# A change to a kernel

A Trainium2 kernel in raw Bass for eight cores. Each change is traced through the code before it is run; then its result is given, and at the end why.

## The inputs

From the reference program:

~~~python
kernel_name = 'mk_seq_postln_d2_jaxref_r4_9bd314'
~~~

The reference program's inputs, by name, type and shape, before any split over the cores:

~~~text
L0_attn_x: float32 [16, 512, 256]
L0_attn_w_qkv: float32 [256, 3072]
L0_attn_w_out: float32 [1024, 256]
L0_ffn_theta: float32 [256, 256]
L0_ffn_phi: float32 [256, 256]
L0_ffn_theta_noise: float32 [256, 256]
L0_ffn_phi_noise: float32 [256, 256]
L1_attn_wq: float32 [256, 256]
L1_attn_wk: float32 [256, 256]
L1_attn_wv: float32 [256, 256]
L1_attn_wgq: float32 [256, 128]
L1_attn_wgk: float32 [256, 128]
L1_attn_wgv: float32 [256, 128]
L1_attn_r_out_w: float32 [128, 256]
L1_attn_gate_local_w: float32 [16, 16]
L1_attn_gate_remote_w: float32 [16, 16]
L1_attn_w_out: float32 [256, 256]
L1_ffn_w_gate: float32 [704, 256]
L1_ffn_w_up: float32 [704, 256]
L1_ffn_w_down: float32 [256, 704]
~~~

## The kernel

This version passes the check below. Parts that the changes do not touch are left out, as marked.

~~~python
from contextlib import ExitStack
import numpy as np
from concourse import mybir
FP32 = mybir.dt.float32
FP32R = mybir.dt.float32r
BF16 = mybir.dt.bfloat16
ACT = mybir.ActivationFunctionType
ALU = mybir.AluOpType
AX = mybir.AxisListType
P = 128
D = 256
DC = D // P
W = 64
SEQ = 512
GT = 256
GROUPS = SEQ // GT
TILES = GT // P
BLOCKS = GT // W
QUAD = 4
HEADS = 16
PAIRS = HEADS // 2
NEG = -3.0e38
MASK_STEPS = 12
EPS = 1e-5
class At:
    def __init__(self, n):
        self.n = n
        self.g = n % GROUPS
        self.b = n % 2
    def after(self, per, k):
        return self.n * per + k
    def next(self):
        return At(self.n + 1)
    def prev(self):
        return At(self.n - 1)
def split_product(nc, out, terms, first=True, last=True):
    for n, ((lh, ll), (rh, rl)) in enumerate(terms):
        nc.tensor.matmul(out, lh, rh, start=(first and n == 0), stop=False)
# ... lines 39 to 44 stand in the diff
def wait_alone(engine, semaphore, value, passed):
    engine.wait_ge(semaphore, value)
    engine.sem_inc(passed, 1)
def ahead(at, j, k, end):
    if j + k < BLOCKS:
        return at, j + k
    return None if end else (at.next(), j + k - BLOCKS)
def behind(at, j, k):
    if j >= k:
        return at, j - k
    return None if at.n == 0 else (at.prev(), j - k + BLOCKS)
def tile_behind(at, j, k):
    block = behind(at, j, k)
    return (block[0], block[1] // 2) if block and block[1] % 2 else None
def block(stage, k, *args):
    def run(at, j, end):
        of = ahead(at, j, k, end) if k >= 0 else behind(at, j, -k)
        if of:
            stage(*of, *args)
    return run
def tile(stage, k):
    def run(at, j, end):
        of = tile_behind(at, j, -k)
        if of:
            stage(*of)
    return run
def group(stage, k, *args):
    def run(at, j, end):
        if k == 0:
            stage(at, *args)
        elif not end:
            stage(at.next(), *args)
    return run
def only(n, stage, *args):
    def run(at, j, end):
        if at.n == n:
            stage(*args)
    return run
def emit_blocks(groups, schedule):
    for n in range(groups):
        for j in range(BLOCKS):
            for run in schedule[j]:
                run(At(n), j, n == groups - 1)
def emit_steps(stages, count, first, last):
    for i in range(first, last + 1):
        for stage, k in stages:
            if 0 <= i + k < count:
                stage(At(i + k))
class Weights:
    pass
def build_identity(nc, ident):
    zeroed = nc.alloc_semaphore("ident_zeroed")
    with nc.Block() as block:
        @block.gpsimd
        def _(pool):
            nc.gpsimd.memset(ident[:], 0.0).then_inc(zeroed, 1)
            pool.wait_ge(zeroed, 1)
            nc.gpsimd.affine_select(ident[:], ident[:], pattern=[[-1, P]], compare_op=ALU.not_equal,
                                    fill=1.0, base=0, channel_multiplier=1)
# ... lines 104 to 110 left out
        for kind, at, own in ((0, 0, True), (1, W, True), (2, 0, True), (0, W, False), (1, 0, False)):
# ... lines 112 to 128 left out
def key_window(KT, c, g, j, rows=slice(0, P)):
    own = (g * BLOCKS + j) * W
    if (g, j) == (0, 0):
        return KT[rows, c, 0:2 * W]
    if j % 2:
        return KT[rows, c, own - W:own + W]
    both = KT[rows, c, own - W:own + W].rearrange("p (b k) -> p b k", b=2)
    return both[:, ::-1, :]
def half(h):
    return slice(h * W, (h + 1) * W)
def phase_attention0(nc, ident, X, x, masks, w_qkv, w_out, region, overlay, others, phases, ffn):
    DH = 64
    INNER = HEADS * DH
    IC = INNER // P
    assert IC == PAIRS
    GROUPS_ALL = len(X)
    BLOCKS_ALL = GROUPS_ALL * BLOCKS
    x_v = x.rearrange("(n t p) d -> n p t d", t=TILES, p=P)
    with ExitStack() as ctx:
        def sb(name, shape, dt=FP32, at=ctx):
            return at.enter_context(nc.sbuf_tensor("a_" + name, shape, dt))
        def bank(name):
            return ctx.enter_context(nc.psum_tensor("a_" + name, [P, 512], FP32))
        def sem(name):
            return nc.alloc_semaphore("a_" + name)
        Wq, Wo = region.projections, region.output
        with ExitStack() as early:
            staged = [sb(f"staged{i}", [P, DC, INNER], at=early) for i in range(3)]
            staged_o = sb("staged_o", [P, IC, D], at=early)
        AO = [sb("att_h", [P, IC, P], FP32R), sb("att_l", [P, IC, P], FP32R)]
        E = [[sb(f"probs{b}{k}", [P, QUAD, 2 * W]) for k in range(2)] for b in range(2)]
        Sm = [sb(f"scores{k}", [P, QUAD, 2 * W]) for k in range(2)]
        PT = [sb(f"probsT{k}", [P, QUAD, 2 * W]) for k in range(2)]
        QT = [sb(f"q{g}", [P, PAIRS, GT]) for g in (1, 0)][::-1]
        Vs = sb("v_shifted", [P, GROUPS * TILES, INNER])
        mhalf = sb("minus_half", [P, 1])
        xT = [sb("xT_h", [P, DC, GT], FP32R), sb("xT_l", [P, DC, GT], FP32R)]
        KT = sb("kT", [P, IC, SEQ])
        Va = sb("v", [P, GROUPS * TILES, INNER])
        negmax = sb("negmax", [P, 2, QUAD])
        sums = sb("sums", [P, 2, 2, QUAD])
        inv = sb("inv", [P, 2, 2, QUAD])
        stats = sb("stats", [P, 6])
        mv = sb("mean_var", [P, 2])
        rstd = sb("rstd", [P, 2])
        PIECES = [(i, first * INNER // 4, last * INNER // 4)
                  for i, first, last in ((0, 0, 1), (0, 1, 2), (0, 2, 4), (1, 0, 2), (1, 2, 4), (2, 0, 2), (2, 2, 4))]
        parts = [tuple(w[:, :, first:last] for w in (staged[i], Wq[i][0], Wq[i][1])) for i, first, last in PIECES]
        O_PARTS = len(parts)
        parts += [tuple(w[:, half * IC // 2:(half + 1) * IC // 2, :] for w in (staged_o, Wo[0], Wo[1])) for half in range(2)]
        w_v = w_qkv.rearrange("(c p) n -> p c n", p=P)
        o_v = w_out.rearrange("(c p) n -> p c n", p=P)
        sources = [w_v[:, :, i * INNER + first:i * INNER + last] for i, first, last in PIECES]
        sources += [o_v[:, half * IC // 2:(half + 1) * IC // 2, :] for half in range(2)]
        def pieces_used(kind, n):
            i = "qkv".index(kind)
            end = (n % 2 + 1) * INNER // 2 if kind == "v" else (n + 1) * INNER // 4
            return next(k + 1 for k, (of, first, last) in enumerate(PIECES) if of == i and end <= last)
        scoreB = [bank(f"score{k}") for k in range(2)]
        transB = [bank(f"trans{k}") for k in range(2)]
        fillB = [bank(f"fill{k}") for k in range(2)]
# ... lines 190 to 195 stand in the diff
        free = QT[0][:].rearrange("p c t -> p (c t)")
        squares = [free[:, t * 2 * D:(t + 1) * 2 * D] for t in range(TILES)]
        sq_sum = [free[:, 2 * TILES * D + n * TILES * D:2 * TILES * D + (n + 1) * TILES * D].rearrange("p (t d) -> p t d", t=TILES) for n in PHASED]
        FFN_DVE = {(0, 0, 0): (phases.angles,), (0, 0, 1): (phases.turns_off, 0), (0, 1, 0): (phases.turns_off, 1),
                   (0, 1, 1): (phases.turns_off, 2), (0, 2, 0): (phases.within_half_turn,), (0, 3, 0): (ffn.scales, 0),
                   (1, 0, 0): (ffn.scales, 1), (1, 0, 1): (ffn.rounds, 0, 0), (1, 1, 0): (ffn.rounds, 0, 1),
                   (1, 2, 0): (ffn.rounds, 0, 2), (1, 3, 0): (ffn.rounds, 0, 3), (2, 0, 0): (ffn.scales, 2),
                   (2, 0, 1): (ffn.rounds, 1, 0), (2, 1, 0): (ffn.rounds, 1, 1), (2, 2, 0): (ffn.rounds, 1, 2),
                   (2, 2, 1): (phases.lows,), (2, 3, 0): (ffn.rounds, 1, 3), (3, 0, 1): (ffn.rounds, 2, 0), (3, 1, 0): (ffn.rounds, 2, 1),
                   (3, 2, 1): (phases.residual, At(0), sq_sum[0])}
        FFN_POOL = {(0, 3): (ffn.over_scale, 0), (1, 1): (ffn.over_scale, 1), (2, 1): (ffn.times_scale, 0),
                    (2, 3): (ffn.over_scale, 2), (3, 0): (ffn.times_scale, 1)}
        FFN_ACT = {(1, 0): (0, 0), (1, 2): (0, 1), (2, 0): (1, 0), (2, 2): (1, 1), (3, 0): (2, 0), (3, 2): (2, 1)}
        def mixed_heads(k):
            return resB[k][:, 0:MIXED].rearrange("p (u q) -> p u q", u=QUAD)
        x_loaded = [sem(f"x_loaded{n}") for n in range(GROUPS_ALL)]
        w_loaded = [sem(f"w_loaded{i}") for i in range(len(parts))]
        w_high, w_low = sem("w_high"), sem("w_low")
        mask_step = sem("mask_step")
        xT_done = sem("xT_done")
        xh_done = sem("xh_done")
        xl_done = sem("xl_done")
        q_proj, k_proj, v_proj = sem("q_proj"), sem("k_proj"), sem("v_proj")
        q_out = sem("q_out")
        k_out, v_out = sem("k_out"), sem("v_out")
        vs_top, vs_bottom = sem("vs_top"), sem("vs_bottom")
        scored = sem("scored")
        masked = sem("masked")
        expd = sem("expd")
        inverted = sem("inverted")
        normed = sem("normed")
        transposed = sem("transposed")
        pT_out = sem("pT_out")
        mixed = sem("mixed")
        ah_out = sem("ah_out")
        al_out = sem("al_out")
        projected = sem("projected")
        added = sem("added")
        stated = sem("stated")
        aggregated = sem("aggregated")
        stats_seen = sem("stats_seen")
        varied = sem("varied")
        rooted = sem("rooted")
        finished = sem("finished")
        phases.noise, phases.turns = [Va[:, TILES + i, :].rearrange("p (c n) -> p c n", c=DC) for i in range(2)]
        FIRST, LAST = At(0), At(GROUPS_ALL - 1)
        FILL = [[("x", 0)], [("q", 0), ("q", 1), ("q", 2)], [("q", 3), ("k", 0)], [("k", 1), ("k", 2)],
                [("k", 3)], [("v", 0), ("v", 1)], [("v", 2)], [("v", 3)]]
        ORDER = [job for jobs in FILL for job in jobs]
        EVACUATED = {"x": (xl_done, 1), "q": (q_out, 4), "k": (k_out, 4), "v": (v_out, 4)}
        def fill_bank(at, kind, n):
            return fillB[(at.g * len(ORDER) + ORDER.index((kind, n))) % 2]
        with nc.Block() as block:
            @block.sync
            def _(sp):
                def shift(at):
                    t0 = at.g * TILES
                    sp.wait_ge(v_out, at.after(4, 4))
                    wait_earlier(sp, mixed, at.after(8, -8))
# ... lines 255 to 260 left out
                for i, (to, _, _) in enumerate(parts):
# ... lines 262 to 275 left out
            def _(pool):
# ... lines 277 to 292 left out
                for n in range(GROUPS_ALL):
                    for j in range(BLOCKS):
# ... lines 295 to 311 left out
            def _(act):
# ... lines 313 to 342 left out
                def body():
                    for n in range(GROUPS_ALL):
                        at, g = At(n), n % GROUPS
                        end = n == LAST.n
                        for j in range(BLOCKS):
                            after = ahead(at, j, 1, end)
                            if after:
                                exps(*after, 0)
                            if end and j in PHASE_BLOCK:
# ... lines 352 to 361 left out
                            if not end:
# ... lines 363 to 372 left out
                            if not end:
                                for job in FILL[2 * j + 1]:
                                    fill(at.next(), *job)
                                if n == 0 and j == BLOCKS - 1:
                                    phases.sines(act)
                                if n == LAST.n - 1 and j == BLOCKS - 2:
                                    act.wait_ge(q_proj, 4 * GROUPS_ALL)
                                    phases.highs(act)
                            else:
# ... lines 382 to 387 left out
                                if j == BLOCKS - 2:
# ... lines 389 to 393 left out
            def _(dve):
                def maximum(at, j, k, first=False):
                    dve.wait_ge(scored, at.after(8, 2 * j + k + 1))
                    if not first:
                        dve.wait_ge(expd, at.after(8, 2 * j + k - 1))
                    masked_lowest(nc, Sm[k], negmax[:, k, :], scoreB[k], masks, at.g, j).then_inc(masked, 1)
# ... lines 400 to 428 left out
                for k in range(2):
                    maximum(FIRST, 0, k, first=True)
# ... lines 431 to 453 left out
                def body():
                    for n in range(GROUPS_ALL):
                        at, g = At(n), n % GROUPS
                        end = n == LAST.n
                        for j in range(BLOCKS):
                            t = j // 2
                            if n == 0 and j == 1:
                                others.vector(dve)
                            if not end:
                                for job in FILL[2 * j]:
                                    fill(at.next(), *job)
                            elif j in PHASE_BLOCK:
                                m = At(PHASE_BLOCK[j])
                                phases.low(dve, m, phase_bank[m.n, 0], xT)
                            for k in range(2):
                                after = ahead(at, j, 1, end)
                                if after:
                                    inverse(*after, k)
                                after = ahead(at, j, 2, end)
                                if after:
                                    maximum(*after, k)
                            before = tile_behind(at, j, 1)
                            if before:
                                statistics(*before)
                            for k in range(2):
                                dve.wait_ge(ah_out, at.after(8, 2 * j + k + 1))
                                cols = slice((j % 2) * W, (j % 2) * W + W)
                                nc.vector.tensor_tensor(AO[1][:, 4 * k:4 * k + 4, cols], mixed_heads(k),
                                                        AO[0][:, 4 * k:4 * k + 4, cols].bitcast(FP32),
                                                        ALU.subtract).then_inc(al_out, 1)
                            if n == LAST.n and j == BLOCKS - 1:
                                phases.residual(dve, At(1), sq_sum[1])
                            if not end:
                                for job in FILL[2 * j + 1]:
                                    fill(at.next(), *job)
                            elif j in PHASE_BLOCK:
                                m = At(PHASE_BLOCK[j])
                                for u in range(TILES):
                                    phases.sums(dve, m, u, squares, sq_sum[m.n])
                            ffn_work(n, j, 0)
                            if j % 2:
                                dve.wait_ge(projected, at.after(2, t + 1))
                                nc.vector.tensor_tensor(X[n][:, t, :], outB, X[n][:, t, :], ALU.add).then_inc(added, 1)
                            if before:
                                normalise(*before)
                            ffn_work(n, j, 1)
                body()
            @block.tensor
            def _(pe):
                def fill(at, kind, n, first=False):
                    b = fill_bank(at, kind, n)
                    i = ORDER.index((kind, n))
                    if i >= 2:
                        before, m = ORDER[i - 2]
                        freed, per = EVACUATED[before]
                        pe.wait_ge(freed, at.after(per, m + 1))
                    elif not first:
                        before, m = ORDER[i - 2]
# ... lines 512 to 523 stand in the diff
                    if first and i:
                        pe.wait_ge(w_low, pieces_used(kind, n))
                    if kind in "qk":
                        for h in range(2):
                            f = (2 * n + h) * P
                            last = split_product(nc, b[:, h * GT:(h + 1) * GT],
                                                 [([w[:, c, f:f + P] for w in Wq["qk".index(kind)]], [v[:, c, :] for v in xT])
                                                  for c in range(DC)])
                        last.then_inc(q_proj if kind == "q" else k_proj, 1)
                    if kind == "v":
                        t, half = divmod(n, 2)
                        f = half * 512
                        split_product(nc, b[:], [([v[:, c, t * P:(t + 1) * P] for v in xT],
                                                  [w[:, c, f:f + 512] for w in Wq[2]]) for c in range(DC)]).then_inc(v_proj, 1)
                def scores(at, j, first=False):
                    if j == 0:
                        pe.wait_ge(q_out, at.after(4, 4))
                        pe.wait_ge(k_out, at.after(4, 4))
                    if not first:
                        pe.wait_ge(masked, at.after(8, 2 * j))
                    for u in range(QUAD):
                        for k in range(2):
                            c = QUAD * k + u
                            for h in range(2):
                                last = nc.tensor.matmul(scoreB[k][half(h ^ k), u * P:(u + 1) * P],
                                                        QT[at.g][half(h), c, j * W:(j + 1) * W],
                                                        key_window(KT, c, at.g, j, half(h)), start=True, stop=True)
                            if u == QUAD - 1:
                                last.then_inc(scored, 1)
                for kind, n in ORDER:
                    if (kind, n) == ("v", 0):
                        scores(FIRST, 0, first=True)
                    fill(FIRST, kind, n, first=True)
                scores(FIRST, 1)
                def body():
                    for n in range(GROUPS_ALL):
                        at, g = At(n), n % GROUPS
                        end = n == LAST.n
# ... lines 562 to 567 stand in the diff
                                ins.then_inc(transposed, 1)
                            if not end:
                                for job in FILL[2 * j]:
                                    fill(at.next(), *job)
                            elif j in PHASE_BLOCK:
                                m = At(PHASE_BLOCK[j])
                                if m.n == 0:
                                    pe.wait_ge(v_out, 4 * GROUPS_ALL)
                                else:
                                    pe.wait_ge(phases.squared, m.after(TILES, -1))
                                phases.transposes(pe, m, phase_bank[m.n, 0])
                            after = ahead(at, j, 2, end)
# ... lines 580 to 585 stand in the diff
                            values = (Va if j % 2 else Vs)[:, g * TILES + t, :]
                            for k in range(2):
                                pe.wait_ge(pT_out, at.after(8, 2 * j + k + 1))
                                wait_earlier(pe, al_out, at.after(8, 2 * j + k - 1))
                                if j % 2 == 0 and k == 0:
                                    wait_earlier(pe, added, at.after(2, t))
                                for u in range(QUAD):
                                    c = QUAD * k + u
                                    for h in range(2):
                                        head = slice(h * W, (h + 1) * W)
                                        ins = nc.tensor.matmul(resB[k][head, u * W:(u + 1) * W],
                                                               values[:, c * P + h * W:c * P + (h + 1) * W],
                                                               PT[k][:, u, half(h ^ k)], start=True, stop=True)
                                ins.then_inc(mixed, 1)
                            if not end:
                                for job in FILL[2 * j + 1]:
                                    fill(at.next(), *job)
                            elif j in PHASE_BLOCK:
                                m = At(PHASE_BLOCK[j])
                                wait_earlier(pe, phases.squared, m.after(TILES, 0))
                                for u in range(TILES):
                                    phases.product(pe, m, u, phase_bank[m.n, 1 + u], xT)
                            if j % 2:
# ... lines 609 to 614 stand in the diff
                                                         for c in range(k * QUAD, (k + 1) * QUAD)], first=k == 0, last=k == 1)
                                ins.then_inc(projected, 1)
                body()
def phases_layer(nc, keep, ident, X, theta, phi, theta_noise, phi_noise):
    def sb(name, shape, dt=FP32):
        return keep.enter_context(nc.sbuf_tensor("b_" + name, shape, dt))
    def sem(name):
        return nc.alloc_semaphore("b_" + name)
    layer = Weights()
    stats, mv = [[sb(f"{name}{b}", [P, TILES, n]) for b in range(2)] for name, n in (("stats", 6), ("mean_var", 2))]
    rstd, offset = [[sb(f"{name}{b}", [P, TILES]) for b in range(2)] for name in ("rstd", "offset")]
    mhalf, mone = sb("minus_half", [P, TILES]), sb("minus_one", [P, TILES])
    loaded, step, sined = sem("angles_loaded"), sem("angle_step"), sem("sined")
    weights_low = sem("weights_low")
    xT_done, multiplied = sem("xT_done"), sem("multiplied")
    xh_done, squared, sized, finished = sem("xh_done"), sem("squared"), sem("sized"), sem("finished")
    xl_done, summed, added, stated = sem("xl_done"), sem("summed"), sem("added"), sem("stated")
    aggregated, varied = sem("aggregated"), sem("varied")
    stats_seen = sem("stats_seen")
    set_up, root_step, rooted = sem("set_up"), sem("root_step"), sem("rooted")
    angle = layer.angle = sb("angle", [P, DC, 2 * D])
    def weights(region):
        layer.parts = [region.enter_context(nc.sbuf_tensor(f"b_w_{part}", [P, DC, 2 * D], FP32R)) for part in "hl"]
    def sync(sp):
        for to, half, src in ((layer.angle, 0, theta), (layer.angle, 1, phi), (layer.noise, 0, theta_noise), (layer.noise, 1, phi_noise)):
            sp.dma_start(to[:, :, half * D:(half + 1) * D],
                         src.rearrange("(c p) n -> p c n", p=P)).then_inc(loaded, 16)
    C1 = 6.28125
    C2 = float(np.float32(np.float16(2 * np.pi - C1)))
    C3 = float(2 * np.pi - C1 - C2)
    ROUND = 1.5 * 2.0 ** 23
    def angles(dve):
        angle, noise, turns = layer.angle, layer.noise, layer.turns
        dve.wait_ge(loaded, 64)
        nc.vector.tensor_tensor(angle[:], angle[:], noise[:], ALU.add).then_inc(step, 1)
        dve.wait_ge(step, 1)
        nc.vector.tensor_scalar(turns[:, :, 0:D], angle[:, :, 0:D], 1 / (2 * np.pi), 0.25, ALU.mult, ALU.add)
        nc.vector.tensor_scalar(turns[:, :, D:2 * D], angle[:, :, D:2 * D], 1 / (2 * np.pi), None, ALU.mult).then_inc(step, 1)
        dve.wait_ge(step, 2)
        nc.vector.tensor_scalar(turns[:], turns[:], ROUND, ROUND, ALU.add, ALU.subtract).then_inc(step, 1)
    def turns_off(dve, i):
        dve.wait_ge(step, 3 + i)
        nc.vector.scalar_tensor_tensor(layer.angle[:], layer.turns[:], -(C1, C2, C3)[i], layer.angle[:],
                                       ALU.mult, ALU.add).then_inc(step, 1)
    def within_half_turn(dve):
        angle = layer.angle
        dve.wait_ge(step, 6)
        nc.vector.tensor_scalar(angle[:, :, 0:D], angle[:, :, 0:D], np.pi / 2, None, ALU.add).then_inc(step, 1)
        dve.wait_ge(step, 7)
        nc.vector.tensor_scalar(angle[:], angle[:], 3.1415925, -3.1415925, ALU.min, ALU.max).then_inc(step, 1)
    def sines(act):
        act.wait_ge(step, 8)
        nc.scalar.activation(layer.angle[:], layer.angle[:], ACT.Sin).then_inc(sined, 1)
    def highs(act):
        act.wait_ge(sined, 1)
        nc.scalar.copy(layer.parts[0][:], layer.angle[:]).then_inc(sined, 1)
    def lows(dve):
        dve.wait_ge(sined, 2)
        nc.vector.tensor_tensor(layer.parts[1][:], layer.angle[:], layer.parts[0][:].bitcast(FP32),
                                ALU.subtract).then_inc(weights_low, 1)
    def transposes(pe, at, bank):
        for t in range(TILES):
            for c in range(DC):
                last = nc.tensor.transpose(bank[:, c * GT + t * P:c * GT + t * P + P], X[at.n][:, t, c * P:(c + 1) * P], ident[:])
        last.then_inc(xT_done, 1)
    def high(act, at, bank, xT, again=False):
# ... lines 681 to 748 left out
def attention1_constants(nc, keep):
# ... lines 750 to 764 left out
    def late(region):
        weights.head_v = region.enter_context(nc.sbuf_tensor("c_head_v", [P, LP, CH, DH1], FP32))
        weights.latent_masks = region.enter_context(nc.sbuf_tensor("c_lat_masks", [P, GROUPS * TILES, LAT], FP32))
        weights.pooled_xT = region.enter_context(nc.sbuf_tensor("c_pooled_xT", [P, DC, 2, LAT], FP32))
    def lay_gates(region):
        weights.gates = region.enter_context(nc.sbuf_tensor("c_w_gates", [P, 2, DC, CH, DH1], FP32))
# ... lines 771 to 814 left out
def attention1_weights(nc, constants, wq, wk, wv, wgq, wgk, wgv, r_out_w, gate_local_w, gate_remote_w, w_out):
# ... lines 816 to 820 left out
    def projections(region):
        weights.projections = [region.enter_context(nc.sbuf_tensor(f"c_w_{part}", [P, DC, NW], FP32R)) for part in "hl"]
    def output(region):
        weights.output = [region.enter_context(nc.sbuf_tensor(f"c_wout_{part}", [P, DC, D], FP32R)) for part in "hl"]
    def used_as_loaded(region):
        weights.latent = region.enter_context(nc.sbuf_tensor("c_w_latent", [P, DC, 2 * P], FP32))
        weights.remote = region.enter_context(nc.sbuf_tensor("c_w_remote", [P, D], FP32))
    def staging(region):
        weights.staged = region.enter_context(nc.sbuf_tensor("c_stage", [P, DC, NW], FP32))
        weights.staged_o = region.enter_context(nc.sbuf_tensor("c_stage_o", [P, DC, D], FP32))
    def sync(sp):
        chunks = "(c p) n -> p c n"
        for src, at in ((wq, 0), (wk, D), (wv, 2 * D), (wgq, 3 * D)):
# ... lines 834 to 858 left out
def phase_attention1(nc, ident, X, masks, w, split, phases, ffn, inputs):
    GROUPS_ALL = len(X)
    GL = GT // POOLED
    with ExitStack() as ctx:
# ... lines 863 to 896 left out
        E = [[sb(f"probs{b}{k}", [P, QUAD, 2 * W]) for k in range(2)] for b in range(BLOCKS)]
        negmax = sb("negmax", [P, 2, QUAD])
        sums = sb("sums", [P, BLOCKS, 2, QUAD])
        inv = sb("inv", [P, BLOCKS, 2, QUAD])
# ... lines 901 to 906 left out
        scoreB = [bank(f"score{k}") for k in range(2)]
# ... lines 908 to 917 left out
        COUNT = {kind: sum(k == kind for k, _ in ORDER) for kind, _ in ORDER}
# ... lines 919 to 947 left out
        al_out = sem("al_out")
# ... lines 949 to 956 left out
        FIRST, LAST = At(0), At(GROUPS_ALL - 1)
# ... lines 958 to 971 left out
        sq_sum = [E[BLOCKS - 1][k][:].rearrange("p u k -> p (u k)").rearrange("p (t d) -> p t d", t=TILES) for k in range(2)]
# ... lines 973 to 975 left out
        with nc.Block() as engines:
            @engines.sync
            def _(sp):
# ... lines 979 to 989 left out
            def _(pool):
# ... lines 991 to 1044 left out
            def _(act):
# ... lines 1046 to 1106 left out
                def after_first(stage):
                    return lambda at, j, end: stage(at, j, end) if at.n else None
                def weight_jobs(last):
                    def run(at, j, end):
                        if end == last:
# ... lines 1112 to 1128 left out
                for k in range(2):
                    probs_out(LAST, BLOCKS - 1, k)
# ... lines 1131 to 1137 left out
            def _(dve):
                def mask_scores(at, j, k, first=False):
                    dve.wait_ge(scored, at.after(8, 2 * j + k + 1))
                    if not first:
                        dve.wait_ge(expd, at.after(8, 2 * j + k - 1))
                    masked_lowest(nc, Sm[k], negmax[:, k, :], scoreB[k], masks, at.g, j).then_inc(masked, 1)
# ... lines 1144 to 1207 left out
                def attention_low(at, t):
                    dve.wait_ge(ah_out, at.after(2, t + 1))
                    nc.vector.tensor_tensor(AO[1][:], gated[2][:], AO[0][:].bitcast(FP32), ALU.subtract).then_inc(al_out, 1)
# ... lines 1211 to 1249 left out
                for k in range(2):
                    mask_scores(FIRST, 0, k, first=True)
# ... lines 1252 to 1261 left out
                def weight_lows(last):
                    def run(at, j, end):
                        if end == last:
# ... lines 1265 to 1274 left out
                def input_scales():
                    def run(at, j, end):
# ... lines 1277 to 1318 left out
            def _(pe):
# ... lines 1320 to 1322 left out
                def fill(at, kind, n):
# ... lines 1324 to 1338 left out
                    if kind == "x":
                        if at.n:
                            pe.wait_ge(phases.finished, at.n + 1)
                        for t in range(TILES):
                            for c in range(DC):
                                last = nc.tensor.transpose(b[:, c * GT + t * P:c * GT + t * P + P],
                                                           X[at.n][:, t, c * P:(c + 1) * P], ident[:])
                    if kind == "q":
                        pe.wait_ge(xl_done, at.after(1, 1))
                    if kind in "qk":
                        for c in range(DC):
                            last = project(b[:, c * GT:(c + 1) * GT], (0 if kind == "q" else D) + c * P)
                    if kind == "v":
                        for t in range(TILES):
                            last = split_product(nc, b[:, t * D:(t + 1) * D],
                                                 [([v[:, c, t * P:(t + 1) * P] for v in xT],
                                                   [w[:, c, 2 * D:3 * D] for w in Wp]) for c in range(DC)])
                    if kind == "l":
                        pe.wait_ge(pooled, at.after(2, 2))
                        project(b[:, 0:GT], 3 * D)
                        for c in range(DC):
                            nc.tensor.matmul(b[:, GT:GT + LAT], Wg[:, c, 0:P], xpT[:, c, 0, :], start=(c == 0), stop=(c == DC - 1))
                        for c in range(DC):
                            last = nc.tensor.matmul(b[:, GT + LAT:GT + LAT + P], xpT[:, c].rearrange("p a l -> p (a l)"),
                                                    Wg[:, c, P:2 * P], start=(c == 0), stop=(c == DC - 1))
                    if kind == "g":
                        pe.wait_ge(q_out, at.after(1, 1))
                        for c in range(DC):
                            last = nc.tensor.matmul(b[:, c * GT:(c + 1) * GT], gates[:, n, c].rearrange("p h d -> p (h d)"),
                                                    QT[:, c, :], start=True, stop=True)
                    if kind == "s":
                        pe.wait_ge(gkv_out, at.after(1, 1))
                        last = nc.tensor.matmul(b[:], GQ[:, n * P:(n + 1) * P], GK[:].rearrange("p h l -> p (h l)"),
                                                start=True, stop=True)
                    if kind == "t":
                        pe.wait_ge(lnormed, at.after(2, n + 1))
                        pairs = lE[n][:].rearrange("p (u a) l -> p u (a l)", a=2)
                        for u in range(LP):
                            last = nc.tensor.transpose(b[:, u * P:(u + 1) * P], pairs[:, u, :], ident[:])
                    if kind == "m":
                        pe.wait_ge(lPT_out, at.after(2, 2))
                        for u in range(LP):
                            last = nc.tensor.matmul(b[:, 0:GT], GV[:, u, :], lPT[:, u, :], start=(u == 0), stop=(u == LP - 1))
                    if kind == "r":
                        pe.wait_ge(rT_out, at.after(1, 1))
                        for c in range(DC):
                            last = nc.tensor.matmul(b[:, c * GT:(c + 1) * GT], Wr[:, c * P:(c + 1) * P], RT[:],
                                                    start=True, stop=True)
                    last.then_inc(filled[kind], 1)
                def scores(at, j, first=False):
                    if j % 2 == 0:
                        pe.wait_ge(q_spread, at.after(4, j + 2))
                    if j == 0:
                        pe.wait_ge(k_out, at.after(1, 1))
                    if not first:
                        pe.wait_ge(masked, at.after(8, 2 * j))
                    for u in range(QUAD):
                        c, pair = divmod(u, 2)
                        for k in range(2):
                            for h in range(2):
                                last = nc.tensor.matmul(scoreB[k][half(h), u * P:(u + 1) * P],
                                                        Qh[at.b][half(k), c, 2 * pair + h, j * W:(j + 1) * W],
                                                        key_window(KT, c, at.g, j, half(k)), start=True, stop=True)
                            if u == QUAD - 1:
                                last.then_inc(scored, 1)
                def project_tile(at, t):
# ... lines 1405 to 1417 stand in the diff
                scores(FIRST, 1)
                for n in LATE:
                    for t in range(TILES):
                        phases.product(pe, At(n), t, late_bank[n, 1 + t], late_xT[n % 2])
                for job in FIRST_ORDER[9:]:
                    fill(FIRST, *job)
                def transposes(at, j):
                    for k in range(2):
                        pe.wait_ge(normed, at.after(8, 2 * j + k + 1))
                        for u in range(QUAD):
                            ins = nc.tensor.transpose(transB[k][:, u * P:(u + 1) * P], E[j][k][:, u, :], ident[:])
                        ins.then_inc(transposed, 1)
                def mix_values(at, j):
                    if j == 0:
                        pe.wait_ge(v_out, at.after(1, 1))
                        for shifted in v_shift:
                            pe.wait_ge(shifted, at.after(16, 16))
                    if j % 2 == 0:
                        wait_earlier(pe, added, at.after(2, j // 2 - 1))
                    values = Va if j % 2 else Vs
                    out = mixed_tile(at.n, j // 2)
                    pe.wait_ge(pT_out, at.after(8, 2 * j + 2))
                    for c in range(DC):
                        for parity in range(2):
                            for u in range(QUAD):
                                k, pair = divmod(u, 2)
                                rows = slice(u * 2 * DH1, (u + 1) * 2 * DH1)
                                ins = nc.tensor.matmul(out[rows, c, (j % 2) * W:(j % 2 + 1) * W],
                                                       values[parity][:, at.g * TILES + j // 2, c * P + rows.start:c * P + rows.stop],
                                                       PT[k][:, 2 * c + pair, half(parity)],
                                                       start=(parity == 0), stop=(parity == 1))
                    ins.then_inc(mixed, 1)
                def weight_jobs(last):
                    def run(at, j, end):
                        if end == last:
                            for m in range(W_JOBS):
                                fill(at.next(), "w", m)
                    return run
                emit_blocks(GROUPS_ALL, [
                    [block(transposes, -1), group(fill, 1, "x", 0), block(scores, 2), group(fill, 1, "q", 0),
                     group(fill, 1, "l", 0), block(mix_values, -1)],
                    [block(transposes, -1), group(fill, 1, "s", 0), group(fill, 1, "s", 1), block(scores, 2),
                     group(fill, 1, "k", 0), group(fill, 1, "g", 0), block(mix_values, -1), tile(project_tile, -2)],
                    [block(transposes, -1), group(fill, 1, "v", 0), group(fill, 1, "g", 1), block(mix_values, -1),
                     block(scores, 2), group(fill, 1, "t", 0), group(fill, 1, "t", 1), weight_jobs(True)],
                    [block(transposes, -1), group(fill, 1, "m", 0), block(scores, 2), group(fill, 1, "r", 0),
                     block(mix_values, -1), only(LAST.n, transposes, LAST, BLOCKS - 1), tile(project_tile, -2),
                     weight_jobs(False)],
                ])
                mix_values(LAST, BLOCKS - 1)
                for m in EARLY:
                    fill(At(GROUPS_ALL), "f", m)
                project_tile(LAST, TILES - 1)
                pe.wait_ge(masked, LAST.after(8, 8))
                pe.wait_ge(pT_out, LAST.after(8, 8))
                for part in range(2):
                    inputs.gate_up(pe, At(0), part)
BLK = 16
HALF_STEP = 1.5 * 2.0 ** 22
# ... lines 1477 to 1482 left out
def ffn_weights(nc, keep, ident, w_gate, w_up, w_down):
# ... lines 1484 to 1511 left out
    def rest(keep):
        weights.down = keep.enter_context(nc.sbuf_tensor("d_w2", [P, FC, D], FP32))
# ... lines 1514 to 1573 left out
    def transposes(pe, i, bank):
        part, tiles = weights.jobs[i][0:2]
        pe.wait_ge(quantised, part + 1)
        for t, src in enumerate(tiles):
            ins = nc.tensor.transpose(bank[:, t * P:(t + 1) * P], src, ident[:])
        ins.then_inc(turned, 1)
    def high(act, i, bank):
        _, _, n, h, _ = weights.jobs[i]
        act.wait_ge(turned, i + 1)
        nc.scalar.copy(h, bank[:, 0:n]).then_inc(highed, 1)
    def low(dve, i, bank):
        _, _, n, h, l = weights.jobs[i]
# ... lines 1586 to 1599 left out
def ffn_inputs(nc, keep, early, ident, x, w):
# ... lines 1601 to 1665 left out
    def transposes(pe, at, bank):
        pe.wait_ge(quantised, at.after(1, 1))
        for c in range(DC):
            ins = nc.tensor.transpose(bank[:, c * P:(c + 1) * P], xq[at.n % QUANTISED][:, c * P:(c + 1) * P], ident[:])
# ... lines 1670 to 1696 left out
def phase_fp4_ffn(nc, ident, x, w, inputs, y, y_stored):
# ... lines 1698 to 1705 left out
    with ExitStack() as ctx:
# ... lines 1707 to 1749 left out
        LAST = TILES_ALL - 1
# ... lines 1751 to 1754 left out
        with nc.Block() as block:
            @block.sync
            def _(sp):
# ... lines 1758 to 1762 left out
            def _(pe):
# ... lines 1764 to 1771 left out
                def h_transposes(at):
                    pe.wait_ge(hquant, at.after(1, 1))
                    wait_earlier(pe, hT_out, at.after(1, 0))
                    for c in range(FC):
                        ins = nc.tensor.transpose(hB[:, c // 3, (c % 3) * P:(c % 3 + 1) * P],
                                                  hq[at.b][:, c * P:(c + 1) * P], ident[:])
# ... lines 1778 to 1788 left out
            def _(act):
# ... lines 1790 to 1809 left out
            def _(pool):
# ... lines 1811 to 1833 left out
            def _(dve):
# ... lines 1835 to 1894 left out
def build_program(nc, L0_attn_x, L0_attn_w_qkv, L0_attn_w_out, L0_ffn_theta, L0_ffn_phi, L0_ffn_theta_noise,
# ... lines 1896 to 1901 left out
    INNER = L0_attn_w_out.shape[0]
    with ExitStack() as keep:
        def sb(name, shape, dt=FP32, at=keep):
            return at.enter_context(nc.sbuf_tensor(name, shape, dt))
        ident = sb("ident", [P, P])
# ... lines 1907 to 1909 left out
        phases = phases_layer(nc, keep, ident, X, L0_ffn_theta, L0_ffn_phi, L0_ffn_theta_noise, L0_ffn_phi_noise)
        split = attention1_weights(nc, constants, L1_attn_wq, L1_attn_wk, L1_attn_wv, L1_attn_wgq, L1_attn_wgk,
                                   L1_attn_wgv, L1_attn_r_out_w, L1_attn_gate_local_w, L1_attn_gate_remote_w, L1_attn_w_out)
        ffn = ffn_weights(nc, keep, ident, L1_ffn_w_gate, L1_ffn_w_up, L1_ffn_w_down)
        PROJECTION = 2 * DC * INNER
        first = Weights()
        with ExitStack() as region:
            first.projections = [[sb(f"a_w{name}_{part}", [P, DC, INNER], FP32R, region) for part in "hl"] for name in "qkv"]
            first.output = [sb(f"a_wout_{part}", [P, INNER // P, D], FP32R, region) for part in "hl"]
# ... lines 1919 to 1935 left out
        with ExitStack() as region:
            sb("region", [P, 3 * PROJECTION + 2 * INNER // P * D], at=region)
            build_identity(nc, ident)
            with nc.cleanup_on_exit():
                phase_attention0(nc, ident, X, x, masks, L0_attn_w_qkv, L0_attn_w_out, first, split, constants, phases, ffn)
            ffn.rest(region)
            with ExitStack() as early:
                inputs = ffn_inputs(nc, region, early, ident, X, ffn)
            with nc.cleanup_on_exit():
                phase_attention1(nc, ident, X, masks, constants, split, phases, ffn, inputs)
            sb("inputs_kept", [P, inputs.SIZE], at=region)
            phase_fp4_ffn(nc, ident, X, ffn, inputs, out.rearrange("b n d -> (b n) d"), out_stored)
# ... lines 1948 to 1964 left out
~~~

## The check

Each version is built for the chip and then run in the instruction-level simulator with its race detector on. The run must end, and the outputs must be finite and agree with the reference within bounds. A version can fail by a data race, a semaphore race, a deadlock, NaN or inf, wrong values, a read of memory that it has not written, or a refusal by the build. The simulator fills memory that was never written with NaN and refuses most reads of bytes that still belong to an earlier tile. The race detector takes semaphore waits and drains, with what follows from them, as order. Queue order serves between TensorE's matmuls and transposes, except in the row-tile case below; on another engine it does not order a compute instruction's write after an earlier compute instruction's read, whatever the distance. It also counts as data races, when nothing orders them, two engines on one PSUM bank and 32-partition quadrant, reads included; two matmuls from different row tiles of one tiling mode into one bank and quadrant; and two Pool instructions in which different Q7 cores both read or both write the same 16 partitions, the cores being counted from each operand's start partition. A wait on an engine's compute instruction covers its earlier compute instructions. Most reads of SBUF or PSUM bytes last written under another tensor's name are refused, padding included.

## Change 1, to the kernel above

~~~diff
--- before.py
+++ after.py
@@ -39,6 +39,10 @@
         nc.tensor.matmul(out, lh, rl, start=False, stop=False)
         ins = nc.tensor.matmul(out, ll, rh, start=False, stop=(last and n == len(terms) - 1))
     return ins
+def keep_busy(nc, out, ident, count):
+    plain = ident[:].bitcast(BF16)
+    for _ in range(count):
+        nc.tensor.matmul(out, plain[:, 0:P], plain, start=True, stop=True)
 def wait_earlier(engine, semaphore, value):
     if not isinstance(value, int) or value > 0:
         engine.wait_ge(semaphore, value)
@@ -190,6 +194,8 @@
         resB = [bank(f"res{k}") for k in range(2)]
         MIXED = QUAD * W
         outB = resB[0][:, MIXED:MIXED + D]
+        spare = resB[1][:, MIXED:MIXED + 2 * P]
+        IDLE = [45, 8, 20, 8]
         PHASED = range(2)
         PHASE_BLOCK = {0: 0, 1: 1}
         phase_bank = {(n, i): fillB[(n * 3 + i) % 2] for n in PHASED for i in range(3)}
@@ -512,12 +518,16 @@
                         freed, per = EVACUATED[before]
                         pe.wait_ge(freed, at.after(per, m + 1 - per))
                     if kind == "x":
+                        if first:
+                            keep_busy(nc, spare, ident, 16)
                         pe.wait_ge(x_loaded[at.n], 16)
                         for t in range(TILES):
                             for c in range(DC):
                                 last = nc.tensor.transpose(b[:, c * GT + t * P:c * GT + t * P + P],
                                                            X[at.n][:, t, c * P:(c + 1) * P], ident[:])
                         last.then_inc(xT_done, 1)
+                        if first:
+                            keep_busy(nc, spare, ident, 14)
                         return
                     if i == 1:
                         pe.wait_ge(xl_done, at.after(1, 1))
@@ -562,6 +572,8 @@
                         for j in range(BLOCKS):
                             t = j // 2
                             for k in range(2):
+                                if end and j == BLOCKS - 1:
+                                    keep_busy(nc, spare, ident, 8)
                                 pe.wait_ge(normed, at.after(8, 2 * j + k + 1))
                                 for u in range(QUAD):
                                     ins = nc.tensor.transpose(transB[k][:, u * P:(u + 1) * P], E[j % 2][k][:, u, :], ident[:])
@@ -580,6 +592,7 @@
                             if after:
                                 scores(*after)
                             if j == 0:
+                                keep_busy(nc, spare, ident, IDLE[n])
                                 pe.wait_ge(v_out, at.after(4, 4))
                                 pe.wait_ge(vs_top, at.after(16, 16))
                                 pe.wait_ge(vs_bottom, at.after(16, 16))
@@ -609,6 +622,8 @@
                                 if n == 0 and t == 0:
                                     pe.wait_ge(w_low, len(parts))
                                 for k in range(2):
+                                    if end and j == BLOCKS - 1:
+                                        keep_busy(nc, spare, ident, 14)
                                     pe.wait_ge(al_out, at.after(8, 2 * j + k + 1))
                                     ins = split_product(nc, outB,
                                                         [([a[:, c, :] for a in AO], [w[:, c, :] for w in Wo])
@@ -1405,13 +1420,17 @@
                     pe.wait_ge(al_out, at.after(2, t + 1))
                     split_product(nc, projected_tile(at.n, t), [([a[:, c, :] for a in AO], [w[:, c, :] for w in Wo])
                                                       for c in range(DC)]).then_inc(projected, 1)
+                spare = scoreB[1][:, 0:2 * P]
+                keep_busy(nc, spare, ident, 6)
                 for job in FIRST_ORDER[0:3]:
                     fill(FIRST, *job)
+                    keep_busy(nc, spare, ident, 8)
                 pe.wait_ge(before_finished, 1)
                 for n in LATE:
                     phases.transposes(pe, At(n), late_bank[n, 0])
                 for job in FIRST_ORDER[3:7]:
                     fill(FIRST, *job)
+                    keep_busy(nc, spare, ident, 8)
                 scores(FIRST, 0, first=True)
                 for job in FIRST_ORDER[7:9]:
                     fill(FIRST, *job)
~~~

### Trace

1. The hunks in order.
 - Hunk 1 adds `keep_busy`: `count` matmuls of `ident`, viewed as BF16, into `out`, with no wait and no increment.
 - Hunk 2 names `spare = resB[1][:, MIXED:MIXED + 2 * P]` and `IDLE = [45, 8, 20, 8]`.
 - Hunk 3 adds 16 matmuls before and 14 after the transposes of the first "x" fill.
 - Hunk 4 adds 8 before each `normed` wait when `end and j == BLOCKS - 1`.
 - Hunk 5 adds `IDLE[n]` at `j == 0`, before the `v_out` wait.
 - Hunk 6 adds 14 before each `al_out` wait of the last projection.
 - Hunk 7 (attention 1) names `spare = scoreB[1][:, 0:2 * P]` and adds 6, then 8 after each of seven fills.

2. Hunk 1, legality. `ident` is `[P, P]` FP32, so the BF16 view is `[128, 256]`. The stationary operand `plain[:, 0:P]` is 128 by 128 and the moving operand is 128 by 256, so the output is `[128, 256]` fp32. The bits of 1.0 are 0x3F800000, whose halves are bf16 0 and bf16 1.0; no NaN arises. Both operands are BF16 in SBUF, and the output is fp32 in PSUM, 1 KiB per partition, within one bank. Who writes `ident`? `build_identity` does, in a Block of its own before the phase; the existing transposes read `ident` after no wait that names it, so the Block's end is what orders it. The operands are sound.

3. Hunk 2, columns. `MIXED = QUAD * W = 256`, so `spare` is columns 256 to 511 of `resB[1]`, all 128 partitions. `outB` is in `resB[0]`, another bank. `mixed_heads(1)` is `resB[1][:, 0:256]`: disjoint bytes, but the same bank and the same four quadrants. The Trainium skill's PSUM page says that a TensorE write and a VectorE or ScalarE read of one bank and quadrant collide even at disjoint columns. Each site therefore has to be ordered against the readers of `resB[1]`, before or after them.

4. Can `start=True` in `spare` spoil values in `resB[1]`? It clears the bits of the bank, not the data. The mix matmuls are single `start=True, stop=True` writes, so no open sum lives there. Row tiles: the mix uses `values[:, ...]` over 128 rows with M = 64, and `keep_busy` uses all 128 rows, so both start at row 0. No value fault.

5. Hunk 3. The first "x" fill stands at the start of the PE queue, before any mix. The readers of `resB[1]` need `mixed`, which is still 0. No other engine is on that bank; `fillB` and `scoreB` are other banks. Nothing to object to.

6. Readers of `resB[1]`. DVE, per block and k: `dve.wait_ge(ah_out, at.after(8, 2 * j + k + 1))`, then a subtract of `mixed_heads(k)` that does `.then_inc(al_out, 1)`. The producer of `ah_out` is in left-out ACT lines. The printed DVE read suffices. For block j, k = 1, `al_out` reaches 8n + 2j + 2 only when that read is complete.

7. Hunk 5, `j == 0`. For n = 0 the bank is unused so far. For n = 1, the previous trip was n = 0, j = 3, an odd j, so PE waited `al_out` at `at.after(8, 2 * j + k + 1)` with k = 1: 8. That covers every DVE read of `resB[1]` so far, and each of those reads follows its own `ah_out` wait. For n = 3 the value passed is 24, likewise complete. `IDLE` has four entries; the FFN tables use n from 0 to 3, so index 3 is the last. This site closes on the projection wait.

8. Hunk 4, n = 3, j = 3. Which `al_out` value has PE passed when the first `keep_busy(nc, spare, ident, 8)` issues at k = 0? Walk back to n = 3, j = 2. There the mix for k = 0 waits `al_out` at 24 + 4 + 0 - 1 = 27, and for k = 1 at 24 + 4 + 1 - 1 = 28. Value 28 covers block 1, k = 1. The k = 1 mix then writes `resB[1][:, 0:256]` and increments `mixed`.

9. What does PE run after that mix? `if not end` is false; `elif j in PHASE_BLOCK` is false, as `PHASE_BLOCK = {0: 0, 1: 1}` has no 2; `if j % 2` is false. The loop goes to j = 3, k = 0, where `keep_busy` is the first thing and `pe.wait_ge(normed, ...)` stands after it. So eight writes to bank `resB[1]` follow the mix directly, with no wait between.

10. Could some other chain order DVE's read of block 2, k = 1 before those writes? That read can start only after the `mixed` increment of the very matmul before them (through `ah_out`), and PE waits on no semaphore after it. Waits passed earlier, such as `pT_out` 30, are met before that mix and cannot cover a read that depends on it. In the other direction DVE waits `ah_out` 30, which follows `mixed`, not the `keep_busy` matmuls, which increment nothing. Neither order holds: TensorE writes and VectorE reads one bank, all quadrants, unordered. This is a bank conflict on every schedule in the detector's sense.

11. Step 10 at k = 1: the second batch comes after the `normed` wait of 31 only. Whether that wait covers `al_out` 30 depends on left-out lines; the first batch decides anyway.

12. Hunk 6, n = 3, j = 3. After the mix for k = 1, the `elif j in PHASE_BLOCK` is false for 3, then the projection runs `keep_busy` 14 before `pe.wait_ge(al_out, ...)` for k = 0. DVE's read of `mixed_heads(1)` for block 3 increments `al_out` to 32; PE has passed only 30 by the mix's own wait of 24 + 6 + 1 - 1. The same unordered pair appears a second time. The batch at k = 1 follows a wait of only 31, still short of 32.

13. Hunk 7. `scoreB[1]` in attention 1 is read by `masked_lowest` after `scored`. All the added batches precede `scores(FIRST, 0, first=True)`, which fully writes the score columns, so values stand. Whether `late_bank` shares this bank is in left-out lines, and is not guessed at. Its matmuls use full rows; scores use `half(k)`, another tiling mode.

14. No added instruction waits or increments, so no deadlock or semaphore race follows, and discarded results alter no output value. The bank conflict in `resB[1]` at n = 3, j = 3, before the first `normed` wait, is certain and met first; the projection batch repeats it. The forecast is a data race reported between the `keep_busy` matmuls and the VectorE (or ScalarE) reads of `mixed_heads(1)`.

Verdict before the run: it fails with a data race (chance of passing: 4 in 100).

### Result

The version failed with a data race.

~~~text
PsumBankConflict: PSUM bank conflict (core 0): Activation READ(a_res1) and the earlier PE WRITE(a_res1) both use PSUM bank 7, partitions 0-31, and nothing orders them: the earlier instruction is PE instruction #1443 and engine Activation is only synchronized with PE instructions through #1423.
Prior Instruction I-3011 :  PE Matmult out=[dt.float32@a_res1_set+256:[[512, 128], [1, 256]]] in=[dt.bfloat16@ident_set:[[256, 128], [1, 256]], dt.bfloat16@ident_set:[[256, 128], [1, 128]]] start_tensor_calc=True stop_tensor_calc=True tile_size=(128, 128) tile_position=(0, 0) 
Current Instruction I-708 : ACT TensorCopy wait:S[a_projected]>=7 out=[dt.float32r@a_att_h_set+512:[[1024, 128], [128, 4], [1, 64]]] in=[dt.float32@a_res1_set:[[512, 128], [1, 256]]]  update:S[a_ah_out]++1
~~~

## Trying a fix

Steps 9 to 11 found this. The ACT read I-708 of `a_res1` is `mixed_heads(1)` of n = 3, block 2. #1423 is likely that mix's last matmul; 8 + 4 + 8 instructions later, #1443 closes step 11's batch. Step 12's batches share the fault; all move to `scoreB[1]`.

~~~diff
--- before.py
+++ after.py
@@ -196,4 +196,5 @@
         outB = resB[0][:, MIXED:MIXED + D]
         spare = resB[1][:, MIXED:MIXED + 2 * P]
+        tail_spare = scoreB[1][:, 0:2 * P]
         IDLE = [45, 8, 20, 8]
         PHASED = range(2)
@@ -574,5 +575,5 @@
                             for k in range(2):
                                 if end and j == BLOCKS - 1:
-                                    keep_busy(nc, spare, ident, 8)
+                                    keep_busy(nc, tail_spare, ident, 8)
                                 pe.wait_ge(normed, at.after(8, 2 * j + k + 1))
                                 for u in range(QUAD):
@@ -624,5 +625,5 @@
                                 for k in range(2):
                                     if end and j == BLOCKS - 1:
-                                        keep_busy(nc, spare, ident, 14)
+                                        keep_busy(nc, tail_spare, ident, 14)
                                     pe.wait_ge(al_out, at.after(8, 2 * j + k + 1))
                                     ins = split_product(nc, outB,
~~~

The last scores are issued at j = 1. VectorE's final `maximum` reads precede its `al_out` 28, which the block 2 mix waits for, so `scoreB[1]` is free at j = 3 without a new wait. `scores` reuses it on `masked` alone, so ScalarE likely never reads it. The `IDLE` batches stay covered by `al_out`. Remaining risks are the change from 64-row to full-row tiles and the left-out `late_bank` in attention 1. Chance of passing: 88 in 100.

The patched version passed the check.

The run confirms that both tail sites, moved to `scoreB[1]`, raise no conflict in the simulator; the patched version was not run on a chip. The patch cures the fault, adds no wait and keeps every count, giving up only `resB[1]` as the tail's target. Neither tail hunk was tested alone. That #1423 is the mix's last matmul, and that ScalarE never reads `scoreB[1]`, rest on left-out lines, as "likely" says.

## Why change 1 failed

The rule comes from the task's check and the PSUM page of the Trainium skill: a TensorE write and a ScalarE or VectorE access to one bank and quadrant need an order, even at disjoint columns. Before the change, PE's only writes to `resB[1]` were the mix matmuls, each after the first block's behind an `al_out` wait that covered the previous block's readers.

On the chip the run would go wrong if the two overlap: the PSUM page measures `PSUM_COLLISION` and wrong reads.

The trace in hindsight. Steps 8 to 10 decided it, and their counts of `al_out` hold. Step 7's "unused so far" at n = 0 overlooks the batches of hunk 3, which had written that bank, though nothing reads them.

Step 14 puts the fault "before the first `normed` wait". That pair is unordered too, but the reported write is likely in the second batch, which also likely answers the doubt of step 11. Step 6 took the ACT side as left out; the message shows the ACT read of `a_res1`.

Step 12's second pair was not reported; the patched version does not have it, since those batches moved as well. Step 13 left `late_bank` open; the patched version keeps the attention 1 lines as they are, and it passed.

To carry over. When filler matmuls are added into spare columns of a PSUM bank, check at each site that every ScalarE or VectorE access to that bank in the quadrants written, whatever its columns, is ordered either before the filler matmuls or after them. A wait of PE's that follows from the access gives the first order; a wait of the accessing engine on the increment of a later PE matmul or transpose gives the second.
